# A change to a kernel

A Trainium2 kernel in raw Bass. Each change is traced through the code before it is run; then its result is given, and at the end why.

## The inputs

From the reference program:

~~~python
kernel_name = 'mk_gps_d1_gnn_r32_90b7ad'
~~~

The reference program's inputs, by name, type and shape:

~~~text
x: float32 [3125, 256]
src: int32 [50000]
dst: int32 [50000]
L0_gnn_W1: float32 [256, 512]
L0_gnn_b1: float32 [512]
L0_gnn_g1: float32 [512]
L0_gnn_bt1: float32 [512]
L0_gnn_W2: float32 [512, 256]
L0_gnn_b2: float32 [256]
L0_gnn_g2: float32 [256]
L0_gnn_bt2: float32 [256]
L0_gnn_eps_gin: float32 []
L0_mix_Wq: float32 [4, 256, 256]
L0_mix_Wk: float32 [4, 256, 256]
L0_mix_Wv: float32 [4, 256, 256]
L0_mix_Wo: float32 [4, 256, 256]
L0_mix_bo: float32 [4, 256]
L0_mix_ln1_g: float32 [4, 256]
L0_mix_ln1_b: float32 [4, 256]
L0_mix_W1: float32 [4, 256, 1024]
L0_mix_b1: float32 [4, 1024]
L0_mix_W2: float32 [4, 1024, 256]
L0_mix_b2: float32 [4, 256]
L0_mix_ln2_g: float32 [4, 256]
L0_mix_ln2_b: float32 [4, 256]
L0_ffn_router_w: float32 [8, 256]
L0_ffn_w1: float32 [8, 256, 256]
L0_ffn_b1: float32 [8, 256]
L0_ffn_w2: float32 [8, 256, 256]
L0_ffn_b2: float32 [8, 256]
~~~

## The kernel

This version passes the check below. Parts that the changes do not touch are left out, as marked.

~~~python
from contextlib import ExitStack
import concourse.bass as bass
from concourse import mybir
F32 = mybir.dt.float32
F16 = mybir.dt.float16
I32 = mybir.dt.int32
U32 = mybir.dt.uint32
ALU = mybir.AluOpType
ACT = mybir.ActivationFunctionType
AX = mybir.AxisListType.X
ds = bass.ds
N, D, L, E = 3125, 256, 4, 8
P = 128
TT = 125
TG = 5
GT = TT * TG
NG = N // GT
NT = N // TT
KC = D // P
FF = 4 * D
FC = FF // P
HEADS, DH = 8, 32
SCALE = DH ** -0.25
EPS = 1e-5
EDGES = 50000
ER = EDGES // TT
# ... lines 27 to 32 stand in the diff
GF = 2 * D
GC = GF // P
W_UP = 64.0
K_UP = 256.0
C_DOWN = 1.0 / (W_UP * K_UP)
PARTS = ((0, 375), (375, 250))
PAIRS = ((0, 250), (250, 250), (500, 125))
PASSES = ((0, 0), (0, 1), (1, 0))
QV0, K0, WO0, WA = 0, KC * 2 * D, KC * 3 * D, 2050
W10, W20, WB = 0, KC * FF, 4100
WAS, WBS = WA // NG, WB // NG
NPRM = 6 * KC + FC
MWC = 8195
MWS = MWC // NG
def build(nc, a):
    ctx = ExitStack()
    with ctx:
# ... lines 50 to 53 left out
        X = sb("X", [TT, NT * D], F32)
        Z = sb("Z", [TT, (NT + 1) * D], F32)
        ft32 = sb("FT", [P, KC * N], F32)[:, :]
        FT = ft32.bitcast(F16).rearrange("p (s c n) -> p s c n", s=2, c=KC)
        KV = sb("KV", [P, 12800], F32)
# ... lines 59 to 63 left out
        H1 = sb("H1", [TT, TG, D], F32)
# ... lines 65 to 72 left out
        PR0 = sb("PR0", [P, 2 * KC], F32)
# ... lines 74 to 76 left out
        EXPO = sb("EXPO", [P, 8], F32)
# ... lines 78 to 85 left out
        KSG = sb("KSG", [P, KC, 3], F32)
# ... lines 87 to 98 left out
        DSTI, DSTF = KV[:TT, 0:ER].bitcast(I32), KV[:TT, ER:2 * ER]
        EDGI = hid32[:, 2750:2750 + NT + 1].bitcast(I32)
        EDGF = sb("EDGF", [P, NT + 1], F32)[:, :]
        JUNK = KV[:TT, 2 * ER:2 * ER + NT * ER].rearrange("p (t n) -> p t n", t=NT)
        ONES = hid32[:, 2800:2800 + P]
        CNT = sb("CNT", [TT, NT + 1], F32)
# ... lines 105 to 126 left out
        GPR = sb("GPR", [P, 3 * GC + 3 * KC], F32)
# ... lines 128 to 133 left out
        BVE = sb("BVE", [P, 4, GC], F32)
# ... lines 135 to 141 left out
        LG = Z[:, 0:NT * E].rearrange("p (t e) -> p t e", e=E)
        RT = Z[:, NT * E:9 * NT * E].rearrange("p (k t e) -> p k t e", k=8, e=E)
        RM = Z[:, 2000:2000 + 6 * NT].rearrange("p (k t) -> p k t", k=6)
        R8 = sb("R8", [TT, E], F32)
        R8I = sb("R8I", [TT, E], I32)
        CB = Z[:, 9 * NT * E:10 * NT * E].rearrange("p (t e) -> p t e", e=E)
# ... lines 148 to 152 left out
        PT = ctx.enter_context(nc.psum_tensor("PT", [P, 2, 512], F32))
        TM = ctx.enter_context(nc.psum_tensor("TM", [P, 2, 512], F32))
        KTP = [b.rearrange("p b c -> p (b c)")[:TT, :TG * P].rearrange("p (j c) -> p j c", j=TG)
               for b in (FFP[:, 0:2, :], FFP[:, 2:4, :])]
        class Unit:
            def __init__(self, k):
                self.ST = sb(f"ST{k}", [TT, TG, 6], F32)
                self.MV = sb(f"MV{k}", [TT, TG, 2], F32)
                self.VE = sb(f"VE{k}", [TT, TG], F32)
                self.RS = sb(f"RS{k}", [TT, TG], F32)
                self.MR = sb(f"MR{k}", [TT, TG], F32)
                self.stats = sem(f"ln{k}_stats")
                self.moments = sem(f"ln{k}_moments")
                self.scales = sem(f"ln{k}_scales")
                self.h = sem(f"ln{k}_h")
                self.turned = sem(f"ln{k}_turned")
# ... lines 169 to 175 stand in the diff
        block = ctx.enter_context(nc.Block())
        def by_twos(engine, body):
            with engine.Fori(0, NG // 2) as i:
                for u in range(2):
                    body(2 * i + u, u, False)
            body(NG - 1, (NG - 1) % 2, True)
        def hold(engine, semaphore, value):
            engine.wait_ge(semaphore, value)
            engine.sem_inc(S["held"], 1)
        def xt(t):
            return X[:, ds(t * D, D)]
        def ft(part, k, off, w):
            return FT[:, part, k, ds(off, w)]
        @block.sync
        def _(sp):
            sp.dma_start(X[:, 0:TG * D].rearrange("p (j d) -> p j d", j=TG),
                         a["x"][0:GT, :].rearrange("(j p) d -> p j d", j=TG)).then_inc(S["x_loaded"], 16)
            sp.dma_start(DSTI, a["dst"]).then_inc(S["dst_loaded"], 16)
            sp.dma_start(PR0[:, :], a["prm0"]).then_inc(S["prm0_loaded"], 16)
            sp.dma_start(EPSB[:, 0:1], a["eps"].broadcast_to([TT, 1])).then_inc(S["prm0_loaded"], 16)
            sp.dma_start(BSF, a["bias"]).then_inc(S["prm0_loaded"], 16)
            sp.sem_inc(S["xhl_free"], 1)
            def load_x(g):
                sp.dma_start(X[:, ds(g * (TG * D), TG * D)].rearrange("p (j d) -> p j d", j=TG),
                             a["x"].rearrange("(g j p) d -> g p j d", g=NG, j=TG)[ds(g, 1)]
                             .rearrange("a p j d -> p (a j) d")).then_inc(S["x_loaded"], 16)
            def load_wa0(g):
                sp.wait_ge(S["wa_used"], g + 1)
                sp.dma_start(STA[:, :], a["wa"][0, :, ds(g, 1), :].rearrange("p a c -> p (a c)"))\
                    .then_inc(S["wa_loaded"], 16)
            def store_xn(g):
                sp.wait_ge(S["xn_hl_lo"], g + 1)
                sp.dma_start(a["xn_hl"].rearrange("(g j p) d -> g p j d", g=NG, j=TG)[ds(g, 1)]
                             .rearrange("a p j d -> p (a j) d"), XHL).then_inc(S["xn_stored"], 16)
                sp.wait_ge(S["xn_stored"], 16 * g + 16)
                sp.sem_inc(S["xhl_free"], 1)
            load_wa0(0)
            with sp.Fori(0, NG - 1) as g:
                sp.wait_ge(S["x_loaded"], 16 * g + 16)
                load_x(g + 1)
            with sp.Fori(0, NG - 1) as g:
# ... lines 217 to 228 left out
            with sp.Fori(0, L) as l:
# ... lines 230 to 232 left out
                def load_wb(l, g):
                    sp.wait_ge(S["wb_used"], l * NG + g + 1)
                    sp.dma_start(STB[:, :], a["wb"][ds(l, 1), :, ds(g, 1), :].rearrange("b p a c -> p (b a c)"))\
                        .then_inc(S["wb_loaded"], 16)
                load_wb(l, 0)
                edges_of(l * NG, range(EXTRA, RING))
                with sp.Fori(1, NG) as g:
                    load_wb(l, g)
                def next_wa(l, g):
                    sp.wait_ge(S["wa_used"], l * NG + g + NG + 1)
                    sp.dma_start(STA[:, :], a["wa"][ds(l + 1, 1), :, ds(g, 1), :].rearrange("b p a c -> p (b a c)"))\
                        .then_inc(S["wa_loaded"], 16)
                with sp.Fori(0, NG - 1) as g:
# ... lines 246 to 249 left out
            sp.wait_ge(S["f2_evac"], L * NG * TG + 1)
            sp.dma_start(GW1, a["gw1"]).then_inc(S["gw_loaded"], 16)
            sp.dma_start(GPR[:, :], a["gprm"]).then_inc(S["gw_loaded"], 16)
            sp.dma_start(RWF[:, 0, :], a["rw"]).then_inc(S["gw_loaded"], 16)
            sp.dma_start(EB1[:, :], a["eb1"]).then_inc(S["gw_loaded"], 16)
            sp.dma_start(EB2, a["eb2"]).then_inc(S["gw_loaded"], 16)
            with sp.Fori(0, NG) as g:
                sp.wait_ge(S["x_in_used"], g + 1)
                sp.dma_start(XIN[:, :, :], a["x"].rearrange("(g j p) d -> g p j d", g=NG, j=TG)[ds(g, 1)]
                             .rearrange("a p j d -> p (a j) d")).then_inc(S["x_in_loaded"], 16)
            sp.wait_ge(S["x_plus"], NG)
            def load_xn(g, u):
                sp.wait_ge(S["xhl_used"], g + 1)
                sp.wait_ge(S["xhl_loaded"], 16 * g + 16)
                sp.dma_start(XHL2[u], a["xn_hl"].rearrange("(g j p) d -> g p j d", g=NG, j=TG)[ds(g, 1)]
                             .rearrange("a p j d -> p (a j) d")).then_inc(S["xhl_loaded"], 16)
            sp.sem_inc(S["xhl_loaded"], 16)
            by_twos(sp, lambda g, u, last: load_xn(g, u))
            with sp.Fori(0, NG) as g:
                sp.wait_ge(S["mw_used"], g + 1)
                sp.dma_start(STM, a["mw"][:, ds(g, 1), :].rearrange("p a c -> p (a c)")).then_inc(S["mw_loaded"], 16)
            with sp.Fori(0, NG) as g:
                sp.wait_ge(S["e_out"], g * (E * TG) + E * TG + 1)
                sp.dma_start(a["out"].rearrange("(g j p) d -> g p j d", g=NG, j=TG)[ds(g, 1)].rearrange("a p j d -> p (a j) d"),
                             X[:, ds(g * (TG * D), TG * D)].rearrange("p (j d) -> p j d", j=TG))\
                    .then_inc(S["out_stored"], 16)
            sp.wait_ge(S["out_stored"], 16 * NG)
        @block.gpsimd
        def _(pool):
            pool.sem_inc(S["wa_used"], 1)
# ... lines 280 to 285 stand in the diff
            pool.memset(SELF, W_UP).then_inc(S["consts0"], 1)
            pool.iota(KIDI[:, :], pattern=[[P, 2]], base=0, channel_multiplier=1).then_inc(S["consts0"], 1)
            pool.iota(IOTI, pattern=[[1, TT]], base=0, channel_multiplier=0).then_inc(S["consts0"], 1)
            pool.iota(R8I[:, :], pattern=[[-1, E]], base=E, channel_multiplier=0).then_inc(S["consts0"], 1)
            pool.iota(EDGI, pattern=[[TT, NT + 1]], base=0, channel_multiplier=0).then_inc(S["consts0"], 1)
            pool.wait_ge(S["consts0"], 8)
# ... lines 292 to 304 stand in the diff
            pool.affine_select(out=SELF, in_=SELF, compare_op=ALU.is_ge, fill=0.0, base=1,
                               pattern=[[2, L], [0, TT]], channel_multiplier=-1).then_inc(S["consts1"], 1)
            hold(pool, S["consts1"], 1)
            pool.tensor_copy(SEL[:, :, :], SELF).then_inc(S["consts"], 1)
            pool.affine_select(out=heads, in_=heads, compare_op=ALU.is_ge, fill=0.0, base=DH - 1,
                               pattern=[[DH, P // DH], [0, DH]], channel_multiplier=-1).then_inc(S["consts"], 1)
            pool.tensor_copy(KIDX[:, 0, :], KIDI[:, :]).then_inc(S["consts"], 1)
            pool.tensor_copy(IOTA[:, :], IOTI).then_inc(S["consts"], 1)
            pool.tensor_copy(R8[:, :], R8I[:, :]).then_inc(S["consts"], 1)
            pool.memset(Z[:, NT * D:(NT + 1) * D], 0.0).then_inc(S["consts"], 1)
            pool.memset(ONES, 1.0).then_inc(S["consts"], 1)
# ... lines 316 to 328 stand in the diff
                pool.wait_ge(S["wa_split"], 3 * i + 2)
                pool.tensor_tensor(WAs[:, 1, ds(g * WAS, WAS)], STA[:, :], WAs[:, 0, ds(g * WAS, WAS)],
                                   ALU.subtract).then_inc(S["wa_split"], 1)
                hold(pool, S["wa_split"], 3 * i + 3)
                pool.sem_inc(S["wa_used"], 1)
            def split_b(i, g):
                hold(pool, S["wb_split"], 3 * i + 1)
                pool.tensor_scalar(STB[:, :], STB[:, :], W_UP, 0.0, ALU.mult, ALU.add).then_inc(S["wb_split"], 1)
                pool.wait_ge(S["wb_split"], 3 * i + 2)
                pool.tensor_tensor(WBs[:, 1, ds(g * WBS, WBS)], STB[:, :], WBs[:, 0, ds(g * WBS, WBS)],
# ... lines 339 to 345 stand in the diff
                split_a(g, g)
            rstd(U1, NG - 1)
            split_a(NG - 1, NG - 1)
            def gathers(n, slots):
                for r in slots:
                    pool.wait_ge(idx_loaded[r], 16 * n + 16)
                    hold(pool, S["agg_mm"], n * RING + r + 1)
                    for c in range(EC):
                        pool.indirect_dma_start(
                            out=GAT[:, r, c, :], out_offset=None, in_=a["xn_hl"],
                            in_offset=bass.IndirectOffsetOnAxis(ap=IDXR[:, r, 2 * c:2 * c + 1].bitcast(U32), axis=0))\
                            .then_inc(gathered[r], 16)
            hold(pool, S["xn_stored"], 16 * NG)
            gathers(0, range(EXTRA))
            with pool.Fori(0, L) as l:
                def phase_a(g):
                    n = l * NG + g
                    pool.wait_ge(S["q_turned"], n * 3 + 1)
                    for j in range(TG):
                        pool.wait_ge(S["q_rinv"], 2 * n + (1 if j < 3 else 2))
                        pool.tensor_tensor(QN[:, j, :].rearrange("p (h c) -> p h c", h=HEADS),
                                           QS[:, j, :].rearrange("p (h c) -> p h c", h=HEADS),
                                           RINV[:, j, :].unsqueeze(2).to_broadcast([TT, HEADS, DH]), ALU.mult)\
                            .then_inc(S["q_norm"], 1)
                    split_b(n, g)
                phase_a(0)
                with pool.Fori(1, NG) as g:
                    phase_a(g)
                gathers(l * NG, range(EXTRA, 4))
                rstd(U2, l * NG)
                gathers(l * NG, range(4, RING))
                with pool.Fori(0, NG - 1) as g:
                    n = l * NG + g
                    gathers(n + 1, range(0, 4))
                    rstd(U2, n + 1)
                    gathers(n + 1, range(4, RING))
                    rstd(U1, n + NG)
# ... lines 383 to 385 left out
                rstd(U1, l * NG + 2 * NG - 1)
            def bn_scales(i, chunks, g0, b0):
                pool.wait_ge(S["bn_mv"], (GC, GC + KC)[i])
                pool.tensor_scalar(BVE[:, 0, :chunks], BMV[:, :chunks, 1], 1.0, EPS, ALU.mult, ALU.add).then_inc(S["bn_step"], 1)
                pool.wait_ge(S["bn_step"], 4 * i + 1)
                pool.tensor_tensor(BVE[:, 1, :chunks], BVE[:, 0, :chunks], EXPO[:, :chunks], ALU.pow).then_inc(S["bn_step"], 1)
                pool.wait_ge(S["bn_step"], 4 * i + 2)
                pool.tensor_tensor(BVE[:, 2, :chunks], BVE[:, 1, :chunks], GPR[:, g0:g0 + chunks], ALU.mult).then_inc(S["bn_step"], 1)
                pool.wait_ge(S["bn_step"], 4 * i + 3)
                pool.tensor_tensor(BVE[:, 0, :chunks], BVE[:, 2, :chunks], BMV[:, :chunks, 0], ALU.mult).then_inc(S["bn_step"], 1)
                pool.wait_ge(S["bn_step"], 4 * i + 4)
                pool.tensor_tensor(BVE[:, 3, :chunks], GPR[:, b0:b0 + chunks], BVE[:, 0, :chunks], ALU.subtract).then_inc(S["bn_b"], 1)
            pool.wait_ge(S["gw_loaded"], 80)
            pool.tensor_scalar(RWF[:, 1, :], RWF[:, 0, :], W_UP, 0.0, ALU.mult, ALU.add).then_inc(S["rw_lo"], 1)
            pool.wait_ge(S["rw_lo"], 1)
            pool.tensor_copy(RW[:, 0, :], RWF[:, 1, :]).then_inc(S["rw_lo"], 1)
            pool.wait_ge(S["rw_lo"], 2)
            pool.tensor_tensor(RW[:, 1, :], RWF[:, 1, :], RW[:, 0, :], ALU.subtract).then_inc(S["rw_lo"], 1)
            hold(pool, U1.h, (L + 1) * NT)
            pool.sem_inc(S["x_in_used"], 1)
            with pool.Fori(0, NG) as g:
                xg = X[:, ds(g * TG * D, TG * D)].rearrange("p (j d) -> p j d", j=TG)
                pool.wait_ge(S["x_in_loaded"], 16 * g + 16)
                pool.tensor_tensor(xg, xg, XIN[:, :, :], ALU.add).then_inc(S["x_plus"], 1)
                hold(pool, S["x_plus"], g + 1)
                pool.sem_inc(S["x_in_used"], 1)
            bn_scales(0, GC, GC, 2 * GC)
            bn_scales(1, KC, 3 * GC + KC, 3 * GC + 2 * KC)
            def add_tokens(g):
                xg = X[:, ds(g * TG * D, TG * D)].rearrange("p (j d) -> p j d", j=TG)
                pool.wait_ge(U3.h, (g + 1) * TG)
                pool.tensor_tensor(xg, xg, H1[:, :, :], ALU.add).then_inc(S["x_tok"], 1)
            rstd(U3, 0)
            with pool.Fori(1, NG) as g:
                add_tokens(g - 1)
                rstd(U3, g)
            add_tokens(NG - 1)
        @block.tensor
        def _(pe):
            pe.sem_inc(S["q_turned"], 1)
            pe.sem_inc(S["ke_turned"], 2)
            pe.sem_inc(S["ctx_mm"], 2)
            for c in ("y_mm", "cb_mm"):
                pe.sem_inc(S[c], 1)
            pe.sem_inc(S["r_turned"], 1)
            pe.sem_inc(S["z_turned"], 1)
            pe.sem_inc(S["agg_mm"], RING)
            for U in (U1, U2, U3):
                pe.sem_inc(U.turned, 1)
            def turn(U, u, H, free, pairs=(0, 1, 2)):
                for i in pairs:
                    off, w = PAIRS[i]
                    pe.wait_ge(U.h, u * TG + (2 * i + 2 if i < 2 else TG))
                    if i in free:
                        pe.wait_ge(*free[i])
                    for t in range(w // TT):
                        for c in range(KC):
                            last = pe.transpose(PT[:, i % 2, c * 250 + t * TT:c * 250 + (t + 1) * TT],
                                                H[:, 2 * i + t, c * P:(c + 1) * P], IDF[:TT, :TT])
                    last.then_inc(U.turned, 1)
            def mm3(out, lhs, rhs, chunks, more=False):
                for k in range(chunks):
                    for s, (x, y) in enumerate(PASSES):
                        last = pe.matmul(out, lhs(x, k), rhs(y, k), start=(k == 0 and s == 0),
                                         stop=(not more and k == chunks - 1 and s == len(PASSES) - 1))
                return last
            pe.wait_ge(S["consts"], 10)
# ... lines 453 to 462 stand in the diff
                                 start=False, stop=True)
            def k_product(l, g, n):
                pe.wait_ge(U1.lo, 3 * n + 4)
                pe.wait_ge(S["kt_lo"], KC * n + KC)
                for m in range(KC):
                    for p, (off, w) in enumerate(PARTS):
                        mm3(FFP[:, 2 * m + p, :w],
                            lambda x, k: WAs[:, x, K0 + k * D + m * P:K0 + k * D + (m + 1) * P],
                            lambda y, k: ft(y, k, g * GT + off, w), KC).then_inc(S["k_mm"], 1)
            def qv_product(l, g, n, tiles=range(TG)):
                for j in tiles:
                    if j != 1:
                        pe.wait_ge(S["qv_evac"], n * TG + 1 + (j - 1 if j else 0))
                    mm3(TM[:TT, j % 2, :], lambda x, k: ft(x, k, g * GT + j * TT, TT),
                        lambda y, k: WAs[:, y, QV0 + k * 2 * D:QV0 + (k + 1) * 2 * D], KC).then_inc(S["qv_mm"], 1)
            def turn_q(n, pairs=(0, 1, 2)):
                for i in pairs:
                    off, w = PAIRS[i]
                    pe.wait_ge(S["q_norm"], n * TG + (2 * i + 2 if i < 2 else TG) + 1)
                    if i != 1:
                        pe.wait_ge(S["q_lo"], n * 3 + 1 + (1 if i else 0))
# ... lines 484 to 487 left out
                    last.then_inc(S["q_turned"], 1)
            def attention_out(l, g, n, first, second):
                for j in range(TG):
                    if j == 0:
                        pe.wait_ge(*first)
                        pe.wait_ge(S["q_lo"], 3 * n + 4)
                    if j == 1:
                        pe.wait_ge(*second)
                    if j > 1:
                        pe.wait_ge(S["ao_evac"], n * TG + j)
                    mm3(TM[:TT, j % 2, :D], lambda x, k: ft(x, k, g * GT + j * TT, TT),
                        lambda y, k: M[:, y, k, :], KC, more=True)
                    bias(TM[:TT, j % 2, :D], l, 0).then_inc(S["ao_mm"], 1)
            def aggregate(n, u, free):
                pe.wait_ge(S["oh_done"], n * RING + u + 1)
# ... lines 503 to 635 left out
            def gnn2(g, u, last_group):
                for m in range(KC):
                    for p, (off, w) in enumerate(PARTS):
# ... lines 639 to 647 left out
                        tiles = range(off // TT, (off + w) // TT)
# ... lines 649 to 726 left out
            def expert_group(g, last):
# ... lines 728 to 735 left out
                with pe.Fori(1, E // 2 - 1) as h:
# ... lines 737 to 742 left out
            pe.wait_ge(S["mw_used"], NG + 1)
            pe.wait_ge(S["log"], NG + 1)
# ... lines 745 to 747 left out
            with pe.Fori(0, NG - 1) as g:
# ... lines 749 to 751 left out
        def _(act):
            def split_hi(stage, loaded, W, w, split, i, g):
                act.wait_ge(loaded, 16 * i + 16)
                act.activation(W[:, 0, ds(g * w, w)], stage[:, :], ACT.Copy, scale=W_UP).then_inc(split, 1)
            def split_hi_a(i, g):
                split_hi(STA, S["wa_loaded"], WAs, WAS, S["wa_split"], i, g)
            def ln_hi(U, u, g, scale, bias, pairs=(0, 1, 2)):
                for i in pairs:
                    off, w = PAIRS[i]
                    act.wait_ge(U.turned, 3 * u + i + 2)
                    for c in range(KC):
                        ps = PT[:, i % 2, c * 250:c * 250 + w]
                        act.activation(ft(0, c, g * GT + off, w), ps, ACT.Identity,
                                       bias=bias[:, c:c + 1], scale=scale[:, c:c + 1]).then_inc(U.hi, 1)
                        act.activation(ps, ps, ACT.Identity,
                                       bias=bias[:, c:c + 1], scale=scale[:, c:c + 1]).then_inc(U.hi, 1)
            act.wait_ge(S["prm0_loaded"], 48)
            act.activation(EPSB[:, 1:2], EPSB[:, 0:1], ACT.Identity, bias=1.0, scale=1.0).then_inc(S["eps_ready"], 1)
            act.wait_ge(S["eps_ready"], 1)
            def rows_of_xn(g):
                for j in range(TG):
                    act.wait_ge(UX.h, g * TG + j + 1)
                    if j == 0:
                        act.wait_ge(S["xhl_free"], g + 1)
                    act.activation(XHL[:, j, 0:D], xt(g * TG + j), ACT.Copy).then_inc(S["xn_hl_hi"], 1)
                    act.activation(Z[:, ds(g * (TG * D) + j * D, D)], xt(g * TG + j), ACT.Copy,
# ... lines 778 to 788 stand in the diff
            def q_hi(g, n, pairs=(0, 1, 2)):
                for i in pairs:
                    off, w = PAIRS[i]
                    act.wait_ge(S["q_turned"], 3 * n + i + 2)
                    act.activation(FT[:, 0, :, ds(g * GT + off, w)],
                                   PT[:, i % 2, 0:500].rearrange("p (c w) -> p c w", c=KC)[:, :, :w],
                                   ACT.Copy, scale=W_UP).then_inc(S["q_hi"], 1)
            def phase_a(l, g, n, with_q):
                act.wait_ge(S["k_max"], 8 * n + 7)
                act.activation(FAC[:, :], KDIF[:, :], ACT.Exp, scale=SCALE / W_UP).then_inc(S["fac"], 1)
                def v_hi(j):
                    act.wait_ge(S["qv_mm"], n * TG + j + 1)
                    act.activation(V[:, 0, j * D:(j + 1) * D], TM[:TT, j % 2, D:2 * D], ACT.Copy).then_inc(S["v_hi"], 1)
                for m in range(KC):
                    for p, (off, w) in enumerate(PARTS):
                        if p == 0:
                            if m == 1:
                                v_hi(0)
                                if with_q:
                                    q_hi(g - 1, n - 1, (0, 1))
                            act.wait_ge(S["ke_turned"], KC * n + m + 1)
                        act.activation(KE[:, m, off:off + w], FFP[:, 2 * m + p, :w], ACT.Exp, bias=NKB[:, m:m + 1],
                                       scale=SCALE / W_UP, accum_out=KSG[:, m, p:p + 1]).then_inc(S["ke"], 1)
                def q_exp(j):
                    act.wait_ge(S["qv_evac"], n * TG + j + 2)
                    act.activation(QS[:, j, :], QS[:, j, :], ACT.Exp, scale=SCALE / W_UP).then_inc(S["q_exp"], 1)
                def kt_hi(m):
                    act.wait_ge(S["ke_turned"], KC * n + m + 3)
                    act.wait_ge(S["ctx_mm"], KC * n + m + 1)
                    act.activation(KT[:, 0, m, :, :], KTP[m], ACT.Copy, scale=K_UP).then_inc(S["kt_hi"], 1)
                def early(pairs):
                    if with_q:
                        q_hi(g - 1, n - 1, pairs)
                    else:
                        ln_hi(U1, n + NG - 1, NG - 1, PRM[:, 16:18], PRM[:, 18:20], pairs)
                if not with_q:
                    act.wait_ge(S["prm_loaded"], 16 * l + 16)
                v_hi(1)
                if not with_q:
                    early((0, 1))
                q_exp(0)
# ... lines 830 to 844 left out
            def gelu(n):
                for m in range(FC):
                    for p, (off, w) in enumerate(PARTS):
                        ps = FFP[:, 2 * (m % 2) + p, :w]
                        act.wait_ge(S["f1_mm"], 16 * n + 2 * m + p + 1)
                        act.activation(HID[:, 0, m, off:off + w], ps, ACT.Gelu, bias=PRM[:, 8 + m:9 + m],
                                       scale=1 / W_UP).then_inc(S["g_hi"], 1)
                        act.activation(ps, ps, ACT.Gelu, bias=PRM[:, 8 + m:9 + m],
                                       scale=1 / W_UP).then_inc(S["g_hi"], 1)
# ... lines 854 to 877 left out
            act.sem_inc(S["zt"], 1)
            act.sem_inc(S["t_evac"], 4)
            act.sem_inc(S["y_evac"], 4)
            act.sem_inc(S["ct"], 1)
# ... lines 882 to 888 left out
            def gnn1(g, u, last):
                for m in range(GC):
                    for p, (off, w) in enumerate(PARTS):
                        act.wait_ge(S["t_mm"], 8 * g + 2 * m + p + 1)
                        act.activation(TH[:, m, ds(g * GT + off, w)], FFP[:, 2 * (m % 2) + p, :w], ACT.Identity,
                                       bias=GPR[:, m:m + 1]).then_inc(S["t_evac"], 1)
                    if m == 1 and not last:
                        zt_copy(g + 1, 1 - u)
            def relu_hi(g, u):
                for m in range(GC):
                    act.activation(HID[:, 0, GC * u + m, :], TH[:, m, ds(g * GT, GT)], ACT.Relu,
                                   bias=BVE[:, 3, m:m + 1], scale=BVE[:, 2, m:m + 1]).then_inc(S["th_hi"], 1)
                    act.activation(TH[:, m, ds(g * GT, GT)], TH[:, m, ds(g * GT, GT)], ACT.Relu,
                                   bias=BVE[:, 3, m:m + 1], scale=BVE[:, 2, m:m + 1]).then_inc(S["th_relu"], 1)
            def gnn2(g, u, last):
                if not last:
                    relu_hi(g + 1, 1 - u)
                for m in range(KC):
                    for p, (off, w) in enumerate(PARTS):
                        hold(act, S["y_mm"], 4 * g + 2 * m + p + 2)
                        act.activation(Y[:, m, ds(g * GT + off, w)], FFP[:, 2 * m + p, :w], ACT.Identity,
                                       bias=GPR[:, 3 * GC + m:3 * GC + m + 1], scale=1 / W_UP).then_inc(S["y_evac"], 1)
# ... lines 911 to 917 left out
            def relu_out(g, u):
                for c in range(KC):
                    act.activation(ZT[:, u, c, :], Y[:, c, ds(g * GT, GT)], ACT.Relu, bias=BVE[:, 3, c:c + 1],
                                   scale=BVE[:, 2, c:c + 1]).then_inc(S["r_relu"], 1)
# ... lines 922 to 949 left out
            def expert_gelu(g, e, q):
                x = g * E + e
                for m in range(KC):
                    for p, (off, w) in enumerate(PARTS):
                        ps = FFP[:, 2 * m + p, :w]
                        hold(act, S["e1_mm"], 4 * x + 2 * m + p + 1)
                        act.activation(HID[:, 0, 2 * q + m, off:off + w], ps, ACT.Gelu,
                                       bias=EB1[:, ds(e * KC + m, 1)], scale=1 / W_UP).then_inc(S["eg_hi"], 1)
                        act.activation(ps, ps, ACT.Gelu, bias=EB1[:, ds(e * KC + m, 1)],
                                       scale=1 / W_UP).then_inc(S["eg_hi"], 1)
# ... lines 960 to 974 left out
        def _(v):
# ... lines 976 to 978 left out
            v.sem_inc(U1.lo, 1)
            v.sem_inc(U2.lo, 1)
            v.sem_inc(U3.lo, 1)
            v.sem_inc(S["oh_loc"], RING)
            v.sem_inc(S["agg_add"], 1)
            v.sem_inc(S["k_sum"], 1)
            for c in ("x1", "log", "cb_add", "e_out", "mw_used"):
                v.sem_inc(S[c], 1)
            v.sem_inc(S["eg_lo"], 4)
            def stats(U, u, src):
                for j in range(TG):
                    v.bn_stats(U.ST[:, j, :], src(j)).then_inc(U.stats, 1)
                hold(v, U.stats, u * TG + TG)
                for j in range(TG):
                    v.bn_aggr(U.MV[:, j, :], U.ST[:, j, :]).then_inc(U.moments, 1)
            def norm(U, u, src, dst):
                v.wait_ge(U.scales, 3 * u + 3)
                for j in range(TG):
                    v.tensor_scalar(dst(j), src(j), U.RS[:, j:j + 1], U.MR[:, j:j + 1], ALU.mult,
                                    ALU.subtract).then_inc(U.h, 1)
            def ln_lo(U, u, g, pairs=(0, 1, 2)):
                for i in pairs:
                    off, w = PAIRS[i]
                    v.wait_ge(U.hi, 12 * u + 4 * (i + 1))
                    v.tensor_tensor(FT[:, 1, :, ds(g * GT + off, w)],
                                    PT[:, i % 2, 0:500].rearrange("p (c w) -> p c w", c=KC)[:, :, :w],
                                    FT[:, 0, :, ds(g * GT + off, w)], ALU.subtract).then_inc(U.lo, 1)
            tile_of = lambda g: lambda j: X[:, ds(g * (TG * D) + j * D, D)]
            def first_norms(g, before, after):
                norm(UX, g, tile_of(g), tile_of(g))
                if after:
                    hold(v, S["x_loaded"], 16 * g + 32)
                    stats(UX, g + 1, tile_of(g + 1))
                if before:
                    v.wait_ge(U1.turned, 3 * (g - 1) + 1)
                    norm(U1, g - 1, tile_of(g - 1), lambda j: H1[:, j, :])
                hold(v, UX.h, (g + 1) * TG)
                stats(U1, g, tile_of(g))
                for j in range(TG):
                    v.wait_ge(S["xn_hl_hi"], g * TG + j + 1)
                    last = v.tensor_tensor(XHL[:, j, D:2 * D], tile_of(g)(j), XHL[:, j, 0:D], ALU.subtract)
                last.then_inc(S["xn_hl_lo"], 1)
                if before:
# ... lines 1022 to 1029 stand in the diff
            v.tensor_copy(SEG[:, :], SEGI[:, :]).then_inc(S["list_step"], 1)
            v.wait_ge(S["list_step"], 2)
            v.tensor_tensor(GRF[:, 0, 0:NT], SEG[:, 1:NT + 1], SEG[:, 0:NT], ALU.subtract).then_inc(S["list_step"], 1)
            v.wait_ge(S["list_step"], 3)
            v.tensor_scalar(GRI[:, :], GRF[:, 0, 0:NT], 1 / EG, (EG - 1) / (2 * EG), ALU.mult, ALU.add).then_inc(S["list_step"], 1)
            v.wait_ge(S["list_step"], 4)
            v.tensor_copy(GRF[:, 1, 0:NT], GRI[:, :]).then_inc(S["list_step"], 1)
            v.memset(GRF[:, 4, :], 1.0).then_inc(S["list_step"], 1)
            v.memset(GRF[:, 3, 0:1], 0.0).then_inc(S["list_step"], 1)
            v.wait_ge(S["list_step"], 7)
            v.tensor_tensor_scan(GRF[:, 2, 0:NT], GRF[:, 4, 0:NT], GRF[:, 1, 0:NT], 0.0, ALU.mult, ALU.add)\
                .then_inc(S["list_step"], 1)
            v.wait_ge(S["list_step"], 8)
            v.scalar_tensor_tensor(GRF[:, 3, 1:NT + 1], GRF[:, 2, 0:NT], -float(EG), SEG[:, 1:NT + 1], ALU.mult, ALU.add)\
                .then_inc(S["list_step"], 1)
            v.wait_ge(S["list_step"], 9)
            v.tensor_tensor(GRF[:, 0, 0:NT], GRF[:, 3, 1:NT + 1], GRF[:, 3, 0:NT], ALU.subtract).then_inc(S["list_step"], 1)
            v.wait_ge(S["consts"], 10)
            v.tensor_scalar(KIDX[:, 1, :], KIDX[:, 0, :], float(EG), None, ALU.mult).then_inc(S["list_step"], 1)
            v.wait_ge(S["list_step"], 10)
            for h in range(2):
                v.tensor_scalar(GMK[:, h, 0, :], GRF[:, 2, 0:NT], KIDX[:, 0, h:h + 1], None, ALU.is_le).then_inc(S["list_step"], 1)
                v.wait_ge(S["list_step"], 11 + 2 * h + 1)
                v.tensor_tensor(GMK[:, h, 1, :], GMK[:, h, 0, :], GRF[:, 0, 0:NT], ALU.mult).then_inc(S["list_step"], 1)
            v.wait_ge(S["list_step"], 15)
            for h in range(2):
                v.tensor_reduce(LSF[:, h, 1:2], GMK[:, h, 0, :], AX, ALU.add).then_inc(S["list_step"], 1)
                v.tensor_reduce(LSF[:, h, 0:1], GMK[:, h, 1, :], AX, ALU.add).then_inc(S["list_step"], 1)
            v.wait_ge(S["list_step"], 19)
            v.tensor_tensor(KIDX[:, 0, :], LSF[:, :, 0], KIDX[:, 1, :], ALU.add).then_inc(S["list_step"], 1)
            v.wait_ge(S["list_step"], 20)
            v.tensor_scalar(LSF[:, :, 0], KIDX[:, 0, :], float(EDGES), None, ALU.min).then_inc(S["g_list"], 1)
            v.wait_ge(S["cnt"], NT - 1)
            v.wait_ge(S["g_list"], 1)
            for w in range(2):
                for h in range(2):
                    v.tensor_scalar(DIAG[:, w, h, :], IDF[:, :], LSF[:, h, w:w + 1], None, ALU.mult).then_inc(S["g_list"], 1)
            v.wait_ge(S["prm0_loaded"], 48)
            v.tensor_scalar(BSF[:, 0:D], BSF[:, 0:D], W_UP, None, ALU.mult).then_inc(S["bias_step"], 1)
            v.tensor_reduce(EVEN[:, 0:1], IDF[:2 * L, 0:2 * L].rearrange("p (l w) -> p w l", w=2)[:, 0, :], AX, ALU.add).then_inc(S["bias_step"], 1)
            v.tensor_reduce(EVEN[:, 1:2], IDF[:2 * L, 0:2 * L].rearrange("p (l w) -> p w l", w=2)[:, 1, :], AX, ALU.add).then_inc(S["bias_step"], 1)
            v.wait_ge(S["bias_step"], 3)
            v.tensor_copy(BSH, BSF).then_inc(S["bias_step"], 1)
            v.wait_ge(S["bias_step"], 4)
            v.tensor_tensor(BSR, BSF, BSH, ALU.subtract).then_inc(S["bias_step"], 1)
            v.wait_ge(S["bias_step"], 5)
            v.tensor_scalar(BSR, BSR, EVEN[:, 1:2], None, ALU.mult).then_inc(S["bias_step"], 1)
            v.wait_ge(S["bias_step"], 6)
            v.scalar_tensor_tensor(BIAS[:, :], BSH, EVEN[:, 0:1], BSR, ALU.mult, ALU.add).then_inc(S["g_list"], 1)
            v.wait_ge(S["cnt_mm"], 2)
            v.tensor_copy(LROW[0:1, :], TM[0:1, 1, :]).then_inc(S["list_ready"], 1)
# ... lines 1081 to 1087 stand in the diff
            norm(U1, NG - 1, tile_of(NG - 1), lambda j: H1[:, j, :])
            hold(v, S["z_init"], NT)
            def one_hot(n, u):
                hold(v, idx_loaded[u], 16 * n + 16)
                v.tensor_scalar(LOC[:, u, :], IDXR[:, u, :].rearrange("p (c w) -> p w c", w=2)[:, 1, :],
                                TBF[:, ds(n * RING + u, 1)], None, ALU.subtract).then_inc(S["oh_loc"], 1)
                v.wait_ge(S["agg_mm"], n * RING + u + 1)
                v.wait_ge(S["oh_loc"], (n + 1) * RING + u + 1)
                for c in range(EC):
                    last = v.tensor_scalar(OH[:, u, c, :], IOTA[:, :], LOC[:, u, c:c + 1], None, ALU.is_equal)
                last.then_inc(S["oh_done"], 1)
            def sums(n, u):
                tile = v.value_load(LROW[0:1, ds(256 + (n * RING + u), 1)], min_val=0, max_val=NT)
                z = Z[:, ds(tile * D, D)]
                v.wait_ge(S["agg_mm"], (n + 1) * RING + u + 1)
                v.wait_ge(S["agg_add"], n * RING + u + 1)
                v.tensor_tensor(z, TM[:TT, u % 2, :D], z, ALU.add).then_inc(S["agg_add"], 1)
            def q_lo(g, n, pairs=(0, 1, 2)):
                for i in pairs:
                    off, w = PAIRS[i]
                    v.wait_ge(S["q_hi"], 3 * n + i + 1)
                    v.scalar_tensor_tensor(FT[:, 1, :, ds(g * GT + off, w)],
                                           PT[:, i % 2, 0:500].rearrange("p (c w) -> p c w", c=KC)[:, :, :w], W_UP,
                                           FT[:, 0, :, ds(g * GT + off, w)], ALU.mult, ALU.subtract)\
                        .then_inc(S["q_lo"], 1)
            def kt_lo(n, m):
                v.wait_ge(S["kt_hi"], KC * n + m + 1)
                v.scalar_tensor_tensor(KT[:, 1, m, :, :], KTP[m], K_UP, KT[:, 0, m, :, :], ALU.mult, ALU.subtract)\
                    .then_inc(S["kt_lo"], 1)
            def ctx_add(n):
                for m in range(KC):
                    v.wait_ge(S["ctx_mm"], KC * n + m + 3)
                    v.wait_ge(S["ctx_scl"], KC * n + m + 1)
                    v.tensor_tensor(CTXA[:, m, :], PT[:, m, :P], CTXA[:, m, :], ALU.add).then_inc(S["ctx_acc"], 1)
            def phase_a(l, g, n, with_q):
                for m in range(KC):
                    for p, (off, w) in enumerate(PARTS):
                        v.wait_ge(S["k_mm"], 4 * n + 2 * m + p + 1)
                        v.tensor_reduce(KMX[:, m, p:p + 1], FFP[:, 2 * m + p, :w], AX, ALU.max).then_inc(S["k_max"], 1)
                v.wait_ge(S["ctx_zero"], 3 * l + 3)
                v.wait_ge(S["k_max"], 8 * n + 4)
                v.tensor_reduce(KM[:, :], KMX[:, :, :], AX, ALU.max).then_inc(S["k_max"], 1)
                v.wait_ge(S["k_max"], 8 * n + 5)
                v.tensor_tensor(KDIF[:, :], KMX[:, :, 2], KM[:, :], ALU.subtract).then_inc(S["k_max"], 1)
                v.tensor_scalar(NKB[:, :], KM[:, :], -SCALE / W_UP, None, ALU.mult).then_inc(S["k_max"], 1)
                v.wait_ge(S["k_max"], 8 * n + 6)
                v.tensor_copy(KMX[:, :, 2], KM[:, :]).then_inc(S["k_max"], 1)
# ... lines 1135 to 1139 left out
                    v.tensor_scalar(CTXA[:, m, :], CTXA[:, m, :], FAC[:, m:m + 1], None, ALU.mult).then_inc(S["ctx_scl"], 1)
                v.wait_ge(S["k_sum"], 2 * n + 1)
                v.tensor_tensor(KSG[:, :, 2], KS[:, :], FAC[:, :], ALU.mult).then_inc(S["k_sum"], 1)
# ... lines 1143 to 1147 left out
                    v.tensor_reduce(QMX[:, j, :], q, AX, ALU.max).then_inc(S["q_max"], 1)
# ... lines 1149 to 1154 left out
                def q_sum(i):
# ... lines 1156 to 1184 left out
                v.tensor_reduce(KS[:, :], KSG[:, :, :], AX, ALU.add).then_inc(S["k_sum"], 1)
# ... lines 1186 to 1195 left out
            def moments(U, u):
# ... lines 1197 to 1209 left out
                st2 = lambda j: tile_stats(U2, n + 1, g + 1, S["ao_evac"], n + 1, j)
                out = lambda j: residual(n, g, S["f2_mm"], F_S, S["f2_evac"], j)
                st1 = lambda j: tile_stats(U1, n + NG, g, S["f2_evac"], n, j)
# ... lines 1213 to 1279 left out
                v.scalar_tensor_tensor(CTX[:, 0, :, :], ctx_t, C_DOWN, heads, ALU.mult, ALU.mult).then_inc(S["ctx_lo"], 1)
                v.scalar_tensor_tensor(CTXM[:, :, :], ctx_t, C_DOWN, heads, ALU.mult, ALU.mult).then_inc(S["ctx_lo"], 1)
                v.wait_ge(S["ctx_lo"], 3 * l + 2)
                v.tensor_tensor(CTX[:, 1, :, :], CTXM[:, :, :], CTX[:, 0, :, :], ALU.subtract).then_inc(S["ctx_lo"], 1)
# ... lines 1284 to 1292 left out
                        tile_stats(U2, n0, 0, S["ao_evac"], n0, j - 1)
# ... lines 1294 to 1309 left out
                v.tensor_copy(H1[:, :, :], Z[:, ds(g * (TG * D), TG * D)].rearrange("p (j d) -> p j d", j=TG)).then_inc(S["zs"], 1)
# ... lines 1311 to 1317 left out
            def th_lo(g, u):
# ... lines 1319 to 1330 left out
                v.sem_inc(S["xhl_used"], 1)
# ... lines 1332 to 1340 left out
            v.sem_inc(S["xhl_used"], 2)
# ... lines 1342 to 1351 left out
                    v.tensor_tensor(x, TM[:TT, j % 2, :D], x, ALU.add).then_inc(S["x1"], 1)
# ... lines 1353 to 1398 left out
            v.tensor_reduce(RM[:, 0, :], LG[:, :, :], AX, ALU.max).then_inc(S["rt"], 1)
            v.wait_ge(S["rt"], 1)
            v.tensor_tensor(wide(0), LG[:, :, :], per(0), ALU.subtract).then_inc(S["rt"], 1)
            v.wait_ge(S["rt"], 3)
            v.tensor_reduce(RM[:, 1, :], wide(1), AX, ALU.add).then_inc(S["rt"], 1)
# ... lines 1404 to 1406 left out
            v.tensor_tensor(wide(2), wide(1), per(2), ALU.mult).then_inc(S["rt"], 1)
# ... lines 1408 to 1411 left out
                v.tensor_reduce(RM[:, 3 + k, :], wide(src), AX, ALU.max).then_inc(S["rt"], 1)
                v.wait_ge(S["rt"], n + 1)
                v.tensor_tensor(wide(3), wide(src), per(3 + k), ALU.is_equal).then_inc(S["rt"], 1)
                v.wait_ge(S["rt"], n + 2)
                v.tensor_tensor(wide(4), wide(3), r8, ALU.mult).then_inc(S["rt"], 1)
                v.wait_ge(S["rt"], n + 3)
                v.tensor_reduce(RM[:, 5, :], wide(4), AX, ALU.max).then_inc(S["rt"], 1)
                v.wait_ge(S["rt"], n + 4)
                v.tensor_tensor(wide(5 + k), wide(4), per(5), ALU.is_equal).then_inc(S["rt"], 1)
# ... lines 1421 to 1423 left out
                    v.scalar_tensor_tensor(wide(7), wide(5), -2.0, wide(2), ALU.mult, ALU.add).then_inc(S["rt"], 1)
# ... lines 1425 to 1427 left out
            v.tensor_tensor(RM[:, 0, :], RM[:, 3, :], RM[:, 4, :], ALU.add).then_inc(S["rt"], 1)
            v.tensor_tensor(wide(0), wide(5), wide(6), ALU.add).then_inc(S["rt"], 1)
            v.wait_ge(S["rt"], n + 2)
            v.tensor_scalar(RM[:, 1, :], RM[:, 0, :], 1e-12, None, ALU.max).then_inc(S["rt"], 1)
            v.tensor_tensor(wide(1), wide(0), wide(2), ALU.mult).then_inc(S["rt"], 1)
# ... lines 1433 to 1435 left out
            v.tensor_tensor(wide(3), wide(1), per(2), ALU.mult).then_inc(S["rt"], 1)
            v.wait_ge(S["rt"], n + 6)
            v.tensor_scalar(CB[:, :, :], wide(3), 1 / W_UP, None, ALU.mult).then_inc(S["comb"], 1)
# ... lines 1439 to 1441 left out
                v.tensor_copy(CBG, RT[:, 3, ds(g * TG, TG), :].rearrange("p t e -> p (t e)")).then_inc(S["cbg"], 1)
# ... lines 1443 to 1455 left out
            def expert_step(g, e, following, q):
                lo = lambda m, p: expert_lo(*following, q, m, p) if following else None
# ... lines 1458 to 1472 left out
                    v.tensor_tensor(x, TM[:TT, j % 2, :D], x, ALU.add).then_inc(S["cb_add"], 1)
# ... lines 1474 to 1545 left out
~~~

## The check

Each version is built for the chip and then run in the instruction-level simulator with its race detector on. The run must end, and the outputs must be finite and agree with the reference within bounds. A version can fail by a data race, a semaphore race, a deadlock, NaN or inf, wrong values, a read of memory that it has not written, or a refusal by the build. The simulator fills memory that was never written with NaN and refuses most reads of bytes that still belong to an earlier tile.

## Change 1, to the kernel above

~~~diff
--- before.py
+++ after.py
@@ -27,6 +27,7 @@
 EC = 4
 EG = EC * P
 UNITS = EDGES // EG + NT
+NA = 14
 RING = 6
 EXTRA = UNITS - L * NG * RING
 assert 0 < EXTRA <= 2
@@ -169,7 +170,7 @@
                 self.hi = sem(f"ln{k}_hi")
                 self.lo = sem(f"ln{k}_lo")
         UX, U1, U2, U3 = Unit("x"), Unit("1"), Unit("2"), Unit("3")
-        names = """edge_consts list_step bn_step x_loaded xn_hl_hi xn_hl_lo xn_stored z_init ctx_scl fac ctx_turned k_sum consts consts0 prm0_loaded prm_loaded wa_loaded wa_used wa_split wb_loaded wb_used wb_split k_mm k_max v_hi q_max qv_mm qv_evac q_exp q_sum q_rinv q_norm q_turned q_hi q_lo ke ke_turned kt_hi kt_lo ctx_zero ctx_mm ctx_acc ctx_lo m_mm m_hi m_lo ao_mm ao_evac f1_mm g_hi g_lo f2_mm f2_evac eps_ready out_stored xhl_free held dst_loaded cnt cnt_mm g_list list_ready consts1 bias_step oh_loc oh_done agg_mm agg_add gw_loaded zs z_turned zt t_mm t_evac t_stat bn_mv bn_b xhl_loaded xhl_used th_relu th_hi th_lo y_mm y_evac y_stat r_relu r_turned x1 x_in_loaded x_in_used x_plus mw_loaded mw_used mw_split rw_lo x_tok log_mm log rt comb cbg cb_turned ct cb_mm cb_add e1_mm eg_hi eg_lo e2_mm e_out""".split()
+        names = """edge_consts dst_float list_step bn_step x_loaded xn_hl_hi xn_hl_lo xn_stored z_init ctx_scl fac ctx_turned k_sum consts consts0 prm0_loaded prm_loaded wa_loaded wa_used wa_split wb_loaded wb_used wb_split k_mm k_max v_hi q_max qv_mm qv_evac q_exp q_sum q_rinv q_norm q_turned q_hi q_lo ke ke_turned kt_hi kt_lo ctx_zero ctx_mm ctx_acc ctx_lo m_mm m_hi m_lo ao_mm ao_evac f1_mm g_hi g_lo f2_mm f2_evac eps_ready out_stored xhl_free held dst_loaded cnt cnt_mm g_list list_ready consts1 bias_step oh_loc oh_done agg_mm agg_add gw_loaded zs z_turned zt t_mm t_evac t_stat bn_mv bn_b xhl_loaded xhl_used th_relu th_hi th_lo y_mm y_evac y_stat r_relu r_turned x1 x_in_loaded x_in_used x_plus mw_loaded mw_used mw_split rw_lo x_tok log_mm log rt comb cbg cb_turned ct cb_mm cb_add e1_mm eg_hi eg_lo e2_mm e_out""".split()
         S = {n: sem(n) for n in names}
         idx_loaded = [sem(f"idx_loaded{u}") for u in range(RING)]
         gathered = [sem(f"gathered{u}") for u in range(RING)]
@@ -280,6 +281,13 @@
             pool.sem_inc(S["wb_used"], 1)
             pool.sem_inc(S["q_norm"], 1)
             pool.sem_inc(S["x_tok"], 1)
+            def rstd(U, u):
+                hold(pool, U.moments, (u + 1) * TG)
+                pool.tensor_scalar(U.VE[:, :], U.MV[:, :, 1], 1.0, EPS, ALU.mult, ALU.add).then_inc(U.scales, 1)
+                pool.wait_ge(U.scales, 3 * u + 1)
+                pool.tensor_tensor(U.RS[:, :], U.VE[:, :], EXPO[:TT, 0:TG], ALU.pow).then_inc(U.scales, 1)
+                pool.wait_ge(U.scales, 3 * u + 2)
+                pool.tensor_tensor(U.MR[:, :], U.MV[:, :, 0], U.RS[:, :], ALU.mult).then_inc(U.scales, 1)
             pool.memset(EXPO[:, :], -0.5).then_inc(S["consts0"], 1)
             pool.memset(IDF[:, :], 0.0).then_inc(S["consts0"], 1)
             pool.memset(MASK[:, :], 1.0).then_inc(S["consts0"], 1)
@@ -292,13 +300,12 @@
             pool.tensor_copy(EDGF, EDGI).then_inc(S["edge_consts"], 1)
             pool.wait_ge(S["edge_consts"], 1)
             pool.tensor_scalar(EDGF, EDGF, 1.0, -0.5, ALU.mult, ALU.add).then_inc(S["edge_consts"], 1)
-            hold(pool, S["dst_loaded"], 16)
-            pool.tensor_copy(DSTF, DSTI).then_inc(S["edge_consts"], 1)
             pool.affine_select(out=IDF[:, :], in_=IDF[:, :], compare_op=ALU.not_equal, fill=1.0, base=0,
                                pattern=[[-1, P]], channel_multiplier=1).then_inc(S["consts0"], 1)
             heads = MASK[:, :].rearrange("p (b c) -> p b c", c=DH)
             pool.affine_select(out=heads, in_=heads, compare_op=ALU.is_ge, fill=0.0, base=0,
                                pattern=[[-DH, P // DH], [0, DH]], channel_multiplier=1).then_inc(S["consts0"], 1)
+            rstd(UX, 0)
             pool.affine_select(out=SELF, in_=SELF, compare_op=ALU.is_ge, fill=0.0, base=0,
                                pattern=[[-2, L], [0, TT]], channel_multiplier=1).then_inc(S["consts0"], 1)
             pool.wait_ge(S["consts0"], 11)
@@ -316,13 +323,6 @@
             pool.memset(CNT[:, 0:1], -float(ER)).then_inc(S["consts"], 1)
             pool.memset(CNT[:, NT:NT + 1], float(ER)).then_inc(S["consts"], 1)
             pool.tensor_scalar(ID64[:, :], IDF[:TT, :TT], W_UP, 0.0, ALU.mult, ALU.add).then_inc(S["consts"], 1)
-            def rstd(U, u):
-                hold(pool, U.moments, (u + 1) * TG)
-                pool.tensor_scalar(U.VE[:, :], U.MV[:, :, 1], 1.0, EPS, ALU.mult, ALU.add).then_inc(U.scales, 1)
-                pool.wait_ge(U.scales, 3 * u + 1)
-                pool.tensor_tensor(U.RS[:, :], U.VE[:, :], EXPO[:TT, 0:TG], ALU.pow).then_inc(U.scales, 1)
-                pool.wait_ge(U.scales, 3 * u + 2)
-                pool.tensor_tensor(U.MR[:, :], U.MV[:, :, 0], U.RS[:, :], ALU.mult).then_inc(U.scales, 1)
             def split_a(i, g):
                 hold(pool, S["wa_split"], 3 * i + 1)
                 pool.tensor_scalar(STA[:, :], STA[:, :], W_UP, 0.0, ALU.mult, ALU.add).then_inc(S["wa_split"], 1)
@@ -339,7 +339,6 @@
                                    ALU.subtract).then_inc(S["wb_split"], 1)
                 hold(pool, S["wb_split"], 3 * i + 3)
                 pool.sem_inc(S["wb_used"], 1)
-            rstd(UX, 0)
             with pool.Fori(0, NG - 1) as g:
                 rstd(UX, g + 1)
                 rstd(U1, g)
@@ -453,10 +452,11 @@
             turn(U1, 0, H1, {2: (U1.lo, 2)})
             pe.wait_ge(S["cnt"], NT - 1)
             pe.matmul(TM[:, 0, 0:NT + 1], ONES[:TT], CNT[:, :], start=True, stop=True).then_inc(S["cnt_mm"], 1)
+            turn(U1, 1, H1, {0: (U1.lo, 4), 2: (U1.lo, 5)})
             pe.wait_ge(S["g_list"], 6)
             pe.matmul(TM[:, 1, :], ONES, DIAG.rearrange("p w h n -> p (w h n)"), start=True, stop=True).then_inc(S["cnt_mm"], 1)
             pe.wait_ge(S["list_ready"], 3)
-            with pe.Fori(1, NG - 1) as g:
+            with pe.Fori(2, NG - 1) as g:
                 turn(U1, g, H1, {0: (U1.lo, g * 3 + 1), 2: (U1.lo, g * 3 + 2)})
             def bias(out, l, w):
                 return pe.matmul(out, SEL[:, ds(l, 1), :].rearrange("p a c -> p (a c)"), BIAS[:, w * D:(w + 1) * D],
@@ -778,11 +778,18 @@
                                    scale=EPSB[:, 1:2]).then_inc(S["z_init"], 1)
             rows_of_xn(0)
             split_hi_a(0, 0)
-            act.wait_ge(S["edge_consts"], 3)
-            for t in range(1, NT):
-                act.activation(JUNK[:, t, :], DSTF, ACT.Sign, bias=EDGF[:TT, t:t + 1], scale=-1.0,
-                               accum_out=CNT[:, t:t + 1]).then_inc(S["cnt"], 1)
-            with act.Fori(1, NG) as g:
+            act.wait_ge(S["edge_consts"], 2)
+            act.wait_ge(S["dst_float"], 1)
+            def count_edges(tiles):
+                for t in tiles:
+                    act.activation(JUNK[:, t, :], DSTF, ACT.Sign, bias=EDGF[:TT, t:t + 1], scale=-1.0,
+                                   accum_out=CNT[:, t:t + 1]).then_inc(S["cnt"], 1)
+            count_edges(range(1, NA))
+            rows_of_xn(1)
+            split_hi_a(1, 1)
+            ln_hi(U1, 0, 0, PR0[:, 0:KC], PR0[:, KC:2 * KC])
+            count_edges(range(NA, NT))
+            with act.Fori(2, NG) as g:
                 rows_of_xn(g)
                 split_hi_a(g, g)
                 ln_hi(U1, g - 1, g - 1, PR0[:, 0:KC], PR0[:, KC:2 * KC])
@@ -1022,8 +1029,11 @@
                     ln_lo(U1, g - 1, g - 1)
             hold(v, S["x_loaded"], 16)
             stats(UX, 0, tile_of(0))
+            v.wait_ge(S["dst_loaded"], 16)
+            v.tensor_copy(DSTF, DSTI).then_inc(S["dst_float"], 1)
             first_norms(0, False, True)
-            first_norms(1, True, True)
+            with v.Fori(1, 3) as g:
+                first_norms(g, True, True)
             v.wait_ge(S["cnt_mm"], 1)
             v.tensor_scalar(SEGI[:, :], TM[:, 0, 0:NT + 1], 0.5, EDGES / 2, ALU.mult, ALU.add).then_inc(S["list_step"], 1)
             v.wait_ge(S["list_step"], 1)
@@ -1081,7 +1091,7 @@
             v.tensor_scalar(TBF[:, :], TM[:, 1, 256:512], float(TT), None, ALU.mult).then_inc(S["list_ready"], 1)
             hold(v, S["list_ready"], 2)
             v.sem_inc(S["list_ready"], 1)
-            with v.Fori(2, NG - 1) as g:
+            with v.Fori(3, NG - 1) as g:
                 first_norms(g, True, True)
             first_norms(NG - 1, True, False)
             v.wait_ge(U1.turned, 3 * (NG - 1) + 1)
~~~

### Trace

1. The diff, in order.
 - `NA = 14` is a new Python constant.
 - `dst_float` is one new semaphore.
 - `rstd` is now defined earlier in the Pool block, with the same text.
 - Pool loses `hold(dst_loaded)` and the `DSTI`→`DSTF` copy, so `edge_consts` now ends at 2. `rstd(UX, 0)` moves between two `affine_select`s.
 - The old `rstd` definition and the old `rstd(UX, 0)` call are gone.
 - PE: `turn(U1, 1, ...)` now sits between the two `cnt_mm` matmuls, and the loop starts at 2.
 - ACT: the waits are `edge_consts` 2 and `dst_float` 1. The counting is split 1..13 and 14..24, with group 1 rows, `split_hi_a(1, 1)` and `ln_hi(U1, 0)` between. The loop starts at 2.
 - DVE: it makes `DSTF`, runs `first_norms` for g = 1, 2 before the list work, and starts the later loop at 3.

2. Constants: NG = 5, NT = 25, TG = 5, TT = 125, ER = 400. The names list holds 110 entries, four Units of 7 give 28 and the ring gives 12, so 150 before and 151 now. The Trainium skill's overview gives 256 on the core, of which some are reserved, so one more likely closes.

3. Pool start. Does `rstd(UX, 0)` read anything unready? It reads `EXPO[:TT, 0:TG]`. The memset is one of eight `consts0` increments (EXPO, IDF, MASK, SELF, KIDI, IOTI, R8I, EDGI), and `pool.wait_ge(S["consts0"], 8)` stands before. It waits for `U.moments` 5, from `stats(UX, 0, tile_of(0))`, which DVE issues after `hold(v, S["x_loaded"], 16)` with no Pool value needed in the printed lines. Its own steps wait scales 1 and 2, so no Q7 core order is assumed. Later `consts0` 11 is met by the 8 plus IDF, heads and SELF, and `rstd` adds nothing to it.

4. `edge_consts` and `DSTF`. Pool increments 1 after the `EDGF` copy, waits 1, and increments 2 after the scale. ACT waits 2, so `EDGF` is final. A leftover wait for 3 would hang; the only printed one was replaced. `DSTI` is loaded by DMA, `v.wait_ge(S["dst_loaded"], 16)` takes the full count, and `v.tensor_copy(DSTF, DSTI)` raises `dst_float` to 1 on completion. ACT waits that before reading `DSTF`. Regions: DSTI is KV 0:400, DSTF 400:800, JUNK 800:10800, all disjoint. The copy converts int32 to fp32 in SBUF, legal on DVE, and the node numbers are below 3125, exact. A later ACT or DVE overwrite of DSTI follows the copy through `dst_float` or the `cnt` chain.

5. Counting. `range(1, 14)` gives 13 and `range(14, 25)` gives 11, total 24 = NT - 1, each column of `CNT` once. Columns 0 and 25 come from Pool memsets under `consts`; the ten `consts` increments are SEL, heads, KIDX, IOTA, R8, Z, ONES, two CNT and ID64. PE waits 10 before everything.

6. Could the new order deadlock? Run trip g = 0 on DVE: `norm(UX, 0)` needs UX.scales 3 (step 3), then `stats(UX, 1)` and `stats(U1, 0)`. The XHL part needs `xn_hl_hi` 1..5, from ACT `rows_of_xn(0)`, which stands before ACT's waits and needs UX.h and `xhl_free` 1, incremented at once by SP. Closed.

7. Trip g = 1. `norm(UX, 1)` needs scales 6: Pool reaches `rstd(UX, 1)` after its constants, moments 10 being there. `U1.turned` 1 is the initial increment. `norm(U1, 0)` needs U1.scales 3, from `rstd(U1, 0)` in the same Pool trip. `xn_hl_hi` 6..10 needs ACT `rows_of_xn(1)`, now after 13 counts that need only steps 4's values; it also waits `xhl_free` 2 from `store_xn(0)`, whose `xn_hl_lo` 1 is done. Then `ln_lo(U1, 0, 0)` needs U1.hi 4, 8, 12. ACT comes to `ln_hi(U1, 0)` after `split_hi_a(1, 1)`, which needs wa_loaded 32, hence wa_used 2, hence Pool `split_a(0, 0)`, hence wa_split 1 from `split_hi_a(0, 0)`, done earlier. PE `turn(U1, 0)` supplies turned 2, 3, 4; its pair 2 waits U1.lo 2, met by 1 + the first `ln_lo` pair. No cycle.

8. Trip g = 2, new before the list. `norm(UX, 2)` needs scales 9: Pool trip 1 does `rstd(UX, 2)` from moments 15 made in DVE trip 1. U1.turned 4 is met by 1 + 3. `norm(U1, 1)` needs U1.scales 6 from `rstd(U1, 1)`, moments 10 also from trip 1. `xn_hl_hi` 11..15 needs ACT `rows_of_xn(2)`, reached after the remaining 11 counts, with UX.h up to 15 present. It needs `xhl_free` 3, from `store_xn(1)`.
 SP's calling lines for it are left out. The bodies printed there need `wa_used` 3 at most up to that store: Pool `split_a(1, 1)` needs wa_split 4 from ACT `split_hi_a(1, 1)`, which now precedes the second batch. No printed line makes these wait for the list.

9. `ln_lo(U1, 1, 1)` needs U1.hi 16, 20, 24, from ACT's loop trip 2 with `ln_hi(U1, 1, 1)`, waiting turned 5, 6, 7. PE must therefore turn group 1 before DVE reaches the list. If it had stayed behind `g_list` 6, the two would block each other. The diff puts it before that wait: PE does the count matmul after cnt 24, then `turn(U1, 1, ...)` with U1.h 7, 9, 10 from `norm(U1, 1)`. Free waits are U1.lo 4 and 5: the counter is 1 + 3 = 4 after `ln_lo(U1, 0)`, then 5 after pair 0 of group 1. The old loop formula at g = 1 gives the same 4 and 5. PT bank 1 for pair 1 is covered since lo 4 implies all three earlier pairs were read. ACT's cnt 24 stands before its trip 2, so PE is not waiting on itself.

10. The list. DVE waits `cnt_mm` 1, already posted. `g_list` goes 1, then 4 DIAG, then 1 BIAS, so 6, and PE multiplies into TM bank 1 while bank 0 holds the counts. `cnt_mm` 2 follows, then `list_ready` 3. Neither bank of TM is touched by `turn`, which uses PT. No PSUM collision arises.

11. Remaining trips. PE loop 2, 3; ACT loop 2, 3, 4 with ln groups 1, 2, 3; DVE 1, 2 | 3 | 4. Each covers every group once as before. `norm(U1, 2)` in trip 3 waits turned 7, after `turn(U1, 1)`, so H1 is not overwritten early. `v.Fori(3, 4)` runs once; its body is already valid with a register index.

12. Could list scratch share memory with what is now written earlier: FT group 1, Z group 2, XHL or H1? The definitions of SEGI, GRF, GMK, LSF and DIAG are left out. For H1 the order would hold anyway: `ln_lo(U1, 1)` implies turn 1 is complete, and `norm(U1, 2)` comes after `list_ready`. For FT group 1, an overlap would spoil values, and the printed lines neither show nor exclude one. KV and `hid32` are the visible homes of the one-time scratch, and neither is newly written.

13. ACT's `ln_hi(U1, 0)` reads `PR0`: `act.wait_ge(S["prm0_loaded"], 48)` precedes it. `IDF` and `ONES` are under `consts` 10 for PE. DVE's `IDF` reads follow its own `consts` 10 wait.

14. Weighing. The riskiest new dependence is DVE trip 2 before the list, needing group 1 turned; it is closed by `turn(U1, 1, H1, {0: (U1.lo, 4), 2: (U1.lo, 5)})` before PE's `g_list` wait. The riskiest new access is ACT reading the `DSTF` that DVE wrote, closed by `act.wait_ge(S["dst_float"], 1)`. A residual risk is the unseen aliasing of list scratch. The forecast is that the version passes.

Verdict before the run: it passes the check (chance of passing: 87 in 100).

### Result

The version passed the check.

## Why change 1 passed

A near version failed with a semaphore race:

~~~text
SemaphoreRace: DVE (I-7413) increments semaphore 128:edge_consts from 2 to 3 and is not ordered after Pool (I-625)'s wait for it >= 1, which can be met by Pool (I-623) (incremented it to 1) and also by this update: on hardware the wait may pass after either.
~~~

From that version to this one:

~~~diff
--- before.py
+++ after.py
@@ -171,5 +171,5 @@
                 self.lo = sem(f"ln{k}_lo")
         UX, U1, U2, U3 = Unit("x"), Unit("1"), Unit("2"), Unit("3")
-        names = """edge_consts list_step bn_step x_loaded xn_hl_hi xn_hl_lo xn_stored z_init ctx_scl fac ctx_turned k_sum consts consts0 prm0_loaded prm_loaded wa_loaded wa_used wa_split wb_loaded wb_used wb_split k_mm k_max v_hi q_max qv_mm qv_evac q_exp q_sum q_rinv q_norm q_turned q_hi q_lo ke ke_turned kt_hi kt_lo ctx_zero ctx_mm ctx_acc ctx_lo m_mm m_hi m_lo ao_mm ao_evac f1_mm g_hi g_lo f2_mm f2_evac eps_ready out_stored xhl_free held dst_loaded cnt cnt_mm g_list list_ready consts1 bias_step oh_loc oh_done agg_mm agg_add gw_loaded zs z_turned zt t_mm t_evac t_stat bn_mv bn_b xhl_loaded xhl_used th_relu th_hi th_lo y_mm y_evac y_stat r_relu r_turned x1 x_in_loaded x_in_used x_plus mw_loaded mw_used mw_split rw_lo x_tok log_mm log rt comb cbg cb_turned ct cb_mm cb_add e1_mm eg_hi eg_lo e2_mm e_out""".split()
+        names = """edge_consts dst_float list_step bn_step x_loaded xn_hl_hi xn_hl_lo xn_stored z_init ctx_scl fac ctx_turned k_sum consts consts0 prm0_loaded prm_loaded wa_loaded wa_used wa_split wb_loaded wb_used wb_split k_mm k_max v_hi q_max qv_mm qv_evac q_exp q_sum q_rinv q_norm q_turned q_hi q_lo ke ke_turned kt_hi kt_lo ctx_zero ctx_mm ctx_acc ctx_lo m_mm m_hi m_lo ao_mm ao_evac f1_mm g_hi g_lo f2_mm f2_evac eps_ready out_stored xhl_free held dst_loaded cnt cnt_mm g_list list_ready consts1 bias_step oh_loc oh_done agg_mm agg_add gw_loaded zs z_turned zt t_mm t_evac t_stat bn_mv bn_b xhl_loaded xhl_used th_relu th_hi th_lo y_mm y_evac y_stat r_relu r_turned x1 x_in_loaded x_in_used x_plus mw_loaded mw_used mw_split rw_lo x_tok log_mm log rt comb cbg cb_turned ct cb_mm cb_add e1_mm eg_hi eg_lo e2_mm e_out""".split()
         S = {n: sem(n) for n in names}
         idx_loaded = [sem(f"idx_loaded{u}") for u in range(RING)]
@@ -779,5 +779,6 @@
             rows_of_xn(0)
             split_hi_a(0, 0)
-            act.wait_ge(S["edge_consts"], 3)
+            act.wait_ge(S["edge_consts"], 2)
+            act.wait_ge(S["dst_float"], 1)
             def count_edges(tiles):
                 for t in tiles:
@@ -1030,5 +1031,5 @@
             stats(UX, 0, tile_of(0))
             v.wait_ge(S["dst_loaded"], 16)
-            v.tensor_copy(DSTF, DSTI).then_inc(S["edge_consts"], 1)
+            v.tensor_copy(DSTF, DSTI).then_inc(S["dst_float"], 1)
             first_norms(0, False, True)
             with v.Fori(1, 3) as g:
~~~

The change moves the `DSTI`→`DSTF` copy from Pool to DVE. It could most easily have broken on the counter this copy raises. Pool increments `edge_consts` after the `EDGF` copy, executes `pool.wait_ge(S["edge_consts"], 1)`, then scales `EDGF` in place. DVE's copy follows only its own work, `x_loaded` and `dst_loaded`; nothing orders it after that Pool wait or after the increment that the wait counts.

The near version let DVE raise `edge_consts` too. The message names the pair: DVE (I-7413) increments from 2 to 3, unordered after Pool (I-625)'s wait for at least 1, which I-623 or DVE could meet. ACT's wait for 3 needed all three increments, so the ambiguous wait is Pool's. The deciding rule, read from the message, is that an increment which a wait does not count on, but which could meet it, must be ordered after that wait or after the increments that the wait counts. What a chip would do there is not run.

Here `v.tensor_copy(DSTF, DSTI).then_inc(S["dst_float"], 1)` leaves `edge_consts` with Pool increments only. ACT waits `edge_consts` at 2 and `dst_float` at 1, so both operands are final. In the kernel before the change, Pool made the copy itself, after its own wait.

The other risk is a deadlock. DVE's g = 2 pass needs `U1.hi` 24, hence `U1.turned` 7, and PE's `turn(U1, 1, ...)` supplies it before the `g_list` wait.

The trace in hindsight. The forecast was right. Steps 4 and 9 decided it: separate counters feed the ACT reads, and group 1 is turned before PE's `g_list` wait. Step 4 lists Pool's increments and wait on `edge_consts` but never says that a DVE increment there could meet the wait for 1; it looked only for a hang from a leftover wait for 3. Step 8 rested on left-out SP calling lines, and step 12 on left-out scratch definitions. The pass settles both doubts for the simulator: no hang, and no overlap that its race detector or the value check reported.

To carry over. When a copy moves to another engine, check every lower wait on the semaphore it raises: if the new engine's increment is ordered neither after such a wait nor after the increments that the wait counts, give the copy its own semaphore and make the consumer wait on both.
